# A change to a kernel

A Trainium2 kernel in raw Bass. Each change is traced through the code before it is run; then its result is given, and at the end why.

## The inputs

From the reference program:

~~~python
kernel_name = 'mk_gnn_preln_d4_gnn_r32_ae6f91'
~~~

The reference program's inputs, by name, type and shape:

~~~text
x: float32 [96, 1024]
src: int32 [1536]
dst: int32 [1536]
edge_type_5: int32 [1536]
edge_weight: float32 [1536]
L0_gnn_edge_type_weights: float32 [4]
L0_gnn_wq: float32 [1024, 1024]
L0_gnn_bq: float32 [1024]
L0_gnn_wk: float32 [1024, 1024]
L0_gnn_bk: float32 [1024]
L0_gnn_wv: float32 [1024, 1024]
L0_gnn_bv: float32 [1024]
L0_gnn_wiq: float32 [1024, 1024]
L0_gnn_biq: float32 [1024]
L0_gnn_wik: float32 [1024, 1024]
L0_gnn_bik: float32 [1024]
L0_gnn_wiv: float32 [1024, 1024]
L0_gnn_biv: float32 [1024]
L0_gnn_wo: float32 [1024, 1024]
L0_gnn_bo: float32 [1024]
L1_gnn_bias: float32 [1024]
L2_gnn_W: float32 [1024, 1024]
L2_gnn_b: float32 [1024]
L3_gnn_W1: float32 [1024, 256]
L3_gnn_b1: float32 [256]
L3_gnn_W2: float32 [256, 1024]
L3_gnn_b2: float32 [1024]
~~~

## The kernel

This version passes the check below. Parts that the changes do not touch are left out, as marked.

~~~python
from contextlib import ExitStack
import concourse.bass as bass
from concourse import mybir
N = 96
D = 1024
H = 16
DH = D // H
MID = 256
E = 1536
P = 128
KT = D // P
EC = E // P
HALF = 512
ETYPES = 4
EPS = 1e-5
SCALE = DH ** -0.5
NEG = 1.0e30
TPC = 2
CW = TPC * D
STORED = ["q", "k", "v", "iq", "ik", "iv", "o", "W"]
STATIONARY = ["q", "k", "iq", "ik", "v"]
SPLIT = ["iv", "o", "W"]
CPL = KT // TPC
NCHUNK = len(STORED) * CPL + 2
def chunks_of(name):
    return [(name, i) for i in range(CPL)]
WHOLE = [c for name in STATIONARY for c in chunks_of(name)]
PARTED = [c for name in SPLIT for c in chunks_of(name)] + [("W1", 0), ("W2", 0)]
LOADS = list(WHOLE)
for at, i in ((8, 0), (10, 1), (19, 2), (23, 3)):
    LOADS.insert(at, ("iv", i))
LOADS += PARTED[CPL:]
RAW_RING = 5
SPLIT_RING = 6
WARM_UP = 12
KEEP_BUSY = (3, 6, 4)
ROWS = N + 1
def gnn_kernel(nc, x, weights, bias_t, bias_rows, b1_row, edge_cols, edge_w, edge_rows, type_w, out):
    f32, f32r, bf16, i32 = (mybir.dt.float32, mybir.dt.float32r, mybir.dt.bfloat16, mybir.dt.int32)
    ALU = mybir.AluOpType
    ACT = mybir.ActivationFunctionType
    AX = mybir.AxisListType
    ctx = ExitStack()
    with ctx:
        def sb(name, shape, dt=f32):
            return ctx.enter_context(nc.sbuf_tensor(name, shape, dt))
        def sem(name):
            return ctx.enter_context(nc.semaphore(name))
        raw = sb("raw", [P, RAW_RING, CW])
        w_hi = sb("w_hi", [P, SPLIT_RING, CW], f32r)
        w_lo = sb("w_lo", [P, SPLIT_RING, CW], f32r)
        set_a, set_b = ((sb(f"{n}_hi", [P, KT, N], f32r), sb(f"{n}_lo", [P, KT, N], f32r))
                        for n in ("set_a", "set_b"))
        parts_of = {"v": set_a, "attn": set_b, "ah2": set_a, "ah3": set_b, "ag": set_a}
        h_t = sb("h_t", [P, KT, N])
        q_t = sb("q_t", [P, KT, N])
        k_t = sb("k_t", [P, KT, N])
        z_t = sb("z_t", [P, KT, N])
        xa = sb("xa", [ROWS, D])
        x_hi = sb("x_hi", [ROWS, D], f32r)
        x_lo = sb("x_lo", [ROWS, D], f32r)
        u = sb("u", [N, D])
        arena = sb("arena", [P, 4096])
# ... lines 64 to 69 left out
        probs_t = arena[0:N, 1536:3072].rearrange("p (h m) -> p h m", h=H)
        v2 = arena[0:N, 3072:4096]
        erow_i = arena[0:2, 0:E].bitcast(i32)
        pick_x = sb("pick_x", [ROWS, N], f32r)
# ... lines 74 to 78 left out
        bt = sb("bt", [P, 6, KT])
# ... lines 80 to 101 left out
        ident = sb("ident", [P, P])
# ... lines 103 to 124 left out
        rs = sb("rs", [N, H])
        u1t = sb("u1t", [N, N])
        hid = u[:, 0:MID]
        ps = ctx.enter_context(nc.psum_tensor("ps", [P, 8, HALF], f32))
        def place(h):
            return 4 * (2 * (h // 8) + h % 2) + h % 8 // 2
        def y_ps(i):
            return ps[0:N, 2 * i:2 * i + 2, :]
        def yt_ps(i, b):
            return ps[:, 2 * i + b, 0:4 * N].rearrange("p (k n) -> p k n", k=4)
        PARTS = [(0, MID, MID + HALF), (1, MID + HALF, D), (2, 0, MID)]
        SL = [slice(a, b) for _, a, b in PARTS]
        U_ORDER = (2, 0, 1)
        def part_of(kt):
            return next(n for n, i in enumerate(U_ORDER) if PARTS[i][1] <= kt * P < PARTS[i][2])
        def part_ps(i):
            bank, a, b = PARTS[i]
            return ps[0:N, bank, 0:b - a]
# ... lines 143 to 148 left out
        S = {}
        def ev(name):
            if name not in S:
                S[name] = sem(name)
            return S[name]
        y_slot = {"q": 0, "k": 1, "iq": 0, "ik": 1, "v": 0, "iv": 1}
        block = ctx.enter_context(nc.Block())
        def raw_slot(c):
            return LOADS.index(c) % RAW_RING
        def wait_raw(eng, c):
            eng.wait_ge(raw_in[raw_slot(c)], 16 * (LOADS.index(c) // RAW_RING + 1))
        def split_index(c):
            return PARTED.index(c)
        def released(c):
            name, i = c
            if i == CPL - 1:
                return ev({"iv": "iv_half", "o": "o_part"}[name]), {"iv": 2, "o": 3}[name]
            return parted_used, sum(1 for n, j in PARTED[:split_index(c) + 1] if j < CPL - 1)
        def stored(c):
            name, i = c
            return NCHUNK - 2 + ["W1", "W2"].index(name) if name in ("W1", "W2") else STORED.index(name) * CPL + i
        def columns(tile):
            return slice(0, CW) if tile is None else slice(tile * D, (tile + 1) * D)
        bias_of = {"q": 0, "k": 1, "v": 2, "iq": 3, "ik": 4}
        NCONST = 5 + EC
        @block.sync
        def _(sp_):
            sp_.dma_start(xa[0:N, :], x).then_inc(ev("x_in"), 16)
            for n, c in enumerate(LOADS):
                if n >= RAW_RING:
                    old = LOADS[n - RAW_RING]
                    if old in WHOLE:
                        sp_.wait_ge(whole_used, WHOLE.index(old) + 1)
                    else:
                        sp_.wait_ge(lo_done, TPC * (split_index(old) + 1))
                sp_.dma_start(raw[:, raw_slot(c), :], weights[stored(c)]).then_inc(raw_in[raw_slot(c)], 16)
                if c == ("iq", 1):
                    sp_.wait_ge(ev("x_parts"), 1)
                    for r in (0, 32):
                        sp_.dma_start(b_rows[r:r + 4, :], bias_rows).then_inc(ev("b_in"), 16)
                    sp_.dma_start(b_rows[DH:DH + 1, :], bias_rows[2:3, :]).then_inc(ev("b_in"), 16)
            sp_.wait_ge(ev("result"), 2)
            sp_.dma_start(out[:, MID:D], xa[0:N, MID:D]).then_inc(ev("stored0"), 16)
            sp_.wait_ge(ev("stored0"), 16)
        @block.gpsimd
        def _(pool):
            pool.iota(iota_i[:], pattern=[[1, N]], base=0, channel_multiplier=0).then_inc(consts, 1)
            pool.memset(ident[:], 0.0).then_inc(consts, 1)
            pool.memset(later[:], 1.0).then_inc(consts, 1)
            pool.wait_ge(consts, 3)
            pool.affine_select(out=ident[:], in_=ident[:], compare_op=ALU.not_equal, fill=1.0, base=0,
                               pattern=[[-1, P]], channel_multiplier=1).then_inc(consts, 1)
            pool.affine_select(out=later[:], in_=later[:], compare_op=ALU.is_gt, fill=0.0, base=0,
                               pattern=[[1, P]], channel_multiplier=-1).then_inc(consts, 1)
            for c in range(EC):
                pool.memset(digit[:, c:c + 1], 16.0 ** c).then_inc(consts, 1)
            pool.wait_ge(ev("ecol_f"), 1)
            step = ev("code_step")
            steps = [0]
            def chained(ins):
                steps[0] += 1
                ins.then_inc(step, 1)
                pool.wait_ge(step, steps[0])
            for t in range(ETYPES + 1):
                k = (t - 1) % ETYPES
                dst = code if t == 0 else vtmp
                chained(pool.tensor_scalar(dst[:], ecol[:, 2, :], float(t), 2.0 ** k, ALU.is_equal, ALU.mult))
                if t:
                    chained(pool.tensor_tensor(code[:], code[:], vtmp[:], ALU.add))
            pool.wait_ge(consts, NCONST)
            chained(pool.tensor_tensor(code[:], code[:], digit[:], ALU.mult))
            pool.wait_ge(ev("ew_in"), 16)
            chained(pool.tensor_copy(ew_parts[:, 0, :], ew[:]))
            chained(pool.tensor_tensor(ew_rest[:, 0, :], ew[:], ew_parts[:, 0, :], ALU.subtract))
            chained(pool.tensor_copy(ew_parts[:, 1, :], ew_rest[:, 0, :]))
            chained(pool.tensor_tensor(ew_rest[:, 1, :], ew_rest[:, 0, :], ew_parts[:, 1, :], ALU.subtract))
            chained(pool.tensor_copy(ew_parts[:, 2, :], ew_rest[:, 1, :]))
            pool.wait_ge(ev("onehots"), 2)
            for i in range(3):
                pool.tensor_tensor(src_oh[:, :, 1 + i, :], src_oh[:, :, 0, :],
                                   ew_parts[:, i, :].unsqueeze(2).broadcast_to((P, EC, N)),
                                   ALU.mult).then_inc(ev("edge_rows"), 1)
            pool.wait_ge(ev("last"), 1)
            chained(pool.tensor_tensor(code[:], code[:], n_later[:], ALU.mult))
            pool.tensor_tensor(dst_oh[:, :, 1, :], dst_oh[:, :, 0, :],
                               code[:].unsqueeze(2).broadcast_to((P, EC, N)), ALU.mult).then_inc(ev("edge_rows"), 1)
            pool.wait_ge(ev("present"), 1)
            pool.wait_ge(ev("classes"), 1)
            chained(pool.tensor_copy(cls[:], cls_i[:]))
            chained(pool.tensor_scalar(mask[:], mask[:], 1.0, NEG, ALU.subtract, ALU.mult))
            pool.wait_ge(ev("softplus"), 1)
            for j in range(ETYPES):
                k = (j + 1) % ETYPES
                chained(pool.tensor_scalar(mtmp[:], cls[:], float(j), sp[0:N, k:k + 1], ALU.is_equal, ALU.mult))
                last = pool.tensor_tensor(mask[:], mask[:], mtmp[:], ALU.add)
                if j < ETYPES - 1:
                    chained(last)
            last.then_inc(ev("mask"), 1)
            for b in range(4):
                pool.wait_ge(ev("row_sum"), b + 1)
                pool.tensor_tensor(probs[:, 4 * b:4 * b + 4, :], probs[:, 4 * b:4 * b + 4, :],
                                   rs[:, 4 * b:4 * b + 4].unsqueeze(2).broadcast_to((N, 4, N)),
                                   ALU.mult).then_inc(ev("normalized"), 1)
        @block.scalar
        def _(act):
# ... lines 254 to 259 left out
            act.dma_start(xa[N:ROWS, :], bias_rows[0:1, :]).then_inc(ev("rows_in"), 16)
            act.dma_start(bt[:], bias_t).then_inc(ev("bt_in"), 16)
            act.dma_start(b1[:], b1_row).then_inc(ev("b1_in"), 16)
            def split(c, tile=None):
                i = split_index(c)
                wait_raw(act, c)
                if i >= SPLIT_RING:
                    used, count = released(PARTED[i - SPLIT_RING])
                    act.wait_ge(used, count)
                s = columns(tile)
                act.activation(w_hi[:, i % SPLIT_RING, s], raw[:, raw_slot(c), s], ACT.Copy)\
                   .then_inc(hi_done, TPC if tile is None else 1)
            def leading(name, src, per, blocks):
                for b in blocks:
                    act.wait_ge(ev(f"{name}_t"), b + 1)
                    s = slice(per * b, per * b + per)
                    act.activation(parts_of[name][0][:, s, :], src[:, s, :], ACT.Copy).then_inc(ev(f"{name}_h"), 1)
            def leading_ps(name, tiles, per):
                for b in range(tiles // per):
                    act.wait_ge(ev(f"{name}_mm"), b + 1)
                    act.activation(parts_of[name][0][:, per * b:per * (b + 1), :],
                                   ps[:, 4 + b, 0:per * N].rearrange("p (k n) -> p k n", k=per),
                                   ACT.Copy).then_inc(ev(f"{name}_h"), 1)
            def root(i):
                act.wait_ge(ev(f"mv{i}"), 1)
                act.activation(std[:, i:i + 1], mv[:, i, 1:2], ACT.Sqrt, bias=eps_t[0:N, :]).then_inc(ev(f"std{i}"), 1)
            root(0)
            act.wait_ge(ev("row_in"), 16)
            act.activation(erow, erow_i, ACT.Copy).then_inc(ev("erow"), 1)
            act.wait_ge(ev("tr_h"), 2)
            act.wait_ge(ev("h_t"), 1)
            act.activation(h_t[:, 4:8, :], ps[:, 3, 0:4 * N].rearrange("p (k n) -> p k n", k=4),
                           ACT.Copy).then_inc(ev("h_t"), 1)
            act.wait_ge(ev("neg_abs"), 1)
            act.activation(spb[:], spa[:], ACT.Exp).then_inc(ev("sp_exp"), 1)
            act.wait_ge(ev("sp_exp"), 1)
            act.activation(sp[:], spb[:], ACT.Ln, bias=1.0).then_inc(ev("sp_ln"), 1)
            act.wait_ge(ev("x_in"), 16)
            act.wait_ge(ev("rows_in"), 16)
            act.activation(x_hi[:], xa[:], ACT.Copy).then_inc(ev("x_hi"), 1)
            split(("iv", 0))
            split(("iv", 1))
            act.wait_ge(ev("deg"), 2)
            act.activation(dsq[:], deg[:], ACT.Sqrt).then_inc(ev("dsq"), 1)
            act.wait_ge(ev("dsq"), 1)
            act.activation(table[:], eps_t[:], ACT.Exp).then_inc(ev("tables"), 1)
            act.wait_ge(ev("b_in"), 48)
            act.activation(b_parts[:], b_rows, ACT.Copy).then_inc(ev("b_hi"), 1)
            split(("iv", 2))
            for b in range(4):
                act.wait_ge(ev("row_max"), b + 1)
                for k in range(4):
                    h = 4 * b + k
                    last = act.activation(probs[:, h, :], probs[:, h, :], ACT.Exp, bias=nmx[:, h:h + 1], scale=-1.0,
                                          accum_out=sm[:, h:h + 1])
                last.then_inc(ev("exps"), 1)
            leading("v", z_t, 4, range(2))
            def evacuate_probs(blocks):
                for b in blocks:
                    act.wait_ge(ev("probs_tr"), b + 1)
                    act.activation(probs_t[:, 4 * b:4 * b + 4, :],
                                   ps[0:N, 4 + b, 0:4 * N].rearrange("p (h m) -> p h m", h=4),
                                   ACT.Copy).then_inc(ev("probs_t"), 1)
            evacuate_probs(range(2))
            split(("iv", 3))
            evacuate_probs(range(2, 4))
            split(("o", 0))
            split(("o", 1))
            def evacuate_v2(hf, name):
                act.wait_ge(ev("iv_half"), hf + 1)
                act.activation(v2[:, hf * HALF:(hf + 1) * HALF], y_ps(y_slot["iv"])[:, hf, :],
                               ACT.Copy).then_inc(ev(name), 1)
            evacuate_v2(0, "v2a")
            split(("o", 2))
            leading("attn", z_t, 2, range(2))
            split(("o", 3))
            evacuate_v2(1, "v2b")
            split(("W", 0))
            leading("attn", z_t, 2, range(2, 4))
            split(("W", 1))
            act.wait_ge(ev("tables"), 2)
            act.activation(table[:], eps_t[:], ACT.Sqrt).then_inc(ev("tables"), 1)
            split(("W", 2))
            split(("W", 3))
            root(1)
            act.wait_ge(ev("tr_u1"), 1)
            act.activation(u1t[:], ps[0:N, 4, 0:N], ACT.Copy).then_inc(ev("u1t"), 1)
            root(2)
            leading_ps("ah2", KT, 2)
            split(("W1", 0))
            split(("W2", 0))
            root(3)
            leading_ps("ah3", KT, 2)
            act.wait_ge(ev("hid_mm"), 1)
            for k in range(2):
                s = slice(k * P, (k + 1) * P)
                act.activation(hid[:, s], ps[0:N, 3, s], ACT.Relu).then_inc(ev("hid"), 1)
            leading_ps("ag", 2, 1)
            act.wait_ge(ev("result"), 3)
            act.dma_start(out[:, 0:MID], xa[0:N, 0:MID]).then_inc(ev("stored1"), 16)
            act.wait_ge(ev("stored1"), 16)
        @block.vector
        def _(dve):
            done = sem("dve_chain")
            chain = [0]
            def link(ins):
                chain[0] += 1
                ins.then_inc(done, 1)
                dve.wait_ge(done, chain[0])
            def split(c, tile=None):
                i = split_index(c)
                dve.wait_ge(hi_done, TPC * i + (TPC if tile is None else tile + 1))
                s = columns(tile)
                dve.tensor_tensor(w_lo[:, i % SPLIT_RING, s], raw[:, raw_slot(c), s],
                                  w_hi[:, i % SPLIT_RING, s].bitcast(f32), ALU.subtract)\
                   .then_inc(lo_done, TPC if tile is None else 1)
            def add_bias(name, dst, blocks=(0, 1)):
                for b in blocks:
                    if b == 0:
                        dve.wait_ge(ev(f"{name}_low"), 1)
                    else:
                        dve.wait_ge(whole_used, CPL * (STATIONARY.index(name) + 1))
                    dve.tensor_tensor(dst[:, 4 * b:4 * b + 4, :], yt_ps(y_slot[name], b),
                                      bt[:, bias_of[name], 4 * b:4 * b + 4].unsqueeze(2).broadcast_to((P, 4, N)),
                                      ALU.add).then_inc(ev(f"{name}_t"), 1)
            def rest(name, src, per, blocks):
                for b in blocks:
                    dve.wait_ge(ev(f"{name}_h"), b + 1)
                    s = slice(per * b, per * b + per)
                    hi, lo = parts_of[name]
                    dve.tensor_tensor(lo[:, s, :], src[:, s, :], hi[:, s, :].bitcast(f32),
                                      ALU.subtract).then_inc(ev(f"{name}_l"), 1)
            def rest_ps(name, tiles, per):
                for b in range(tiles // per):
                    s = slice(per * b, per * (b + 1))
                    hi, lo = parts_of[name]
                    dve.wait_ge(ev(f"{name}_h"), b + 1)
                    dve.tensor_tensor(lo[:, s, :], ps[:, 4 + b, 0:per * N].rearrange("p (k n) -> p k n", k=per),
                                      hi[:, s, :].bitcast(f32), ALU.subtract).then_inc(ev(f"{name}_l"), 1)
            def bn(i, seg, xt):
                return dve.bn_stats(stats[:, i, seg, :], xt)
            def aggregate(i, nseg):
                dve.bn_aggr(mv[:, i, :], stats[:, i, 0:nseg, :]).then_inc(ev(f"mv{i}"), 1)
            def reciprocal_std(i):
                dve.wait_ge(ev(f"std{i}"), 1)
                link(dve.reciprocal(rstd[:, i:i + 1], std[:, i:i + 1]))
# ... lines 406 to 419 left out
            for hf in range(2):
                s = slice(hf * HALF, (hf + 1) * HALF)
                if hf:
                    reciprocal_std(0)
                    dve.wait_ge(consts, 5)
                    dve.tensor_scalar(a_s[:], ident[0:N, 0:N], rstd[:, 0:1], None, ALU.mult).then_inc(ev("scale0"), 1)
                dve.tensor_scalar(u[:, s], xa[0:N, s], mv[:, 0, 0:1], 0.0, ALU.subtract, ALU.max).then_inc(ev("h0"), 1)
            def one_hots(oh, k):
                dve.tensor_tensor(oh[:, :, 0, :], iota[:].unsqueeze(1).broadcast_to((P, EC, N)),
                                  ecol[:, k, :].unsqueeze(2).broadcast_to((P, EC, N)),
                                  ALU.is_equal).then_inc(ev("onehots"), 1)
# ... lines 431 to 451 left out
            dve.wait_ge(ev("counted"), EC)
            dve.tensor_scalar(n_later[:], n_later[:], 0.0, None, ALU.is_equal).then_inc(ev("last"), 1)
            dve.wait_ge(ev("sp_ln"), 1)
            link(dve.tensor_scalar(spa[:], tw[:], 0.0, None, ALU.max))
            dve.tensor_tensor(sp[:], sp[:], spa[:], ALU.add).then_inc(ev("softplus"), 1)
            dve.wait_ge(ev("bt_in"), 16)
            add_bias("q", q_t)
            dve.wait_ge(ev("x_hi"), 1)
            dve.tensor_tensor(x_lo[:], xa[:], x_hi[:].bitcast(f32), ALU.subtract).then_inc(ev("x_parts"), 1)
            dve.tensor_tensor(pick_x[:], ident[0:ROWS, 0:N], ident[0:ROWS, N:N + 1].broadcast_to((ROWS, N)),
                              ALU.add).then_inc(ev("x_parts"), 1)
            for i, r in ((0, 1), (1, 3)):
                dve.tensor_tensor(pick_b[:, i, :], ident[0:DH + 1, r:r + 1].broadcast_to((DH + 1, N)),
                                  ident[0:DH + 1, 32 + r:33 + r].broadcast_to((DH + 1, N)),
                                  ALU.add).then_inc(ev("x_parts"), 1)
            split(("iv", 0))
            add_bias("k", k_t)
            dve.wait_ge(ev("graph_mm"), 2)
            dve.tensor_tensor(cnt[:, 0, :], ps[0:N, 5, 0:N], ident[0:N, 0:N], ALU.add).then_inc(ev("cnt0"), 1)
            link(dve.scalar_tensor_tensor(out=cls[:], in0=ident[0:N, 0:N], scalar=0.5, in1=ps[0:N, 5, N:2 * N],
                                          op0=ALU.mult, op1=ALU.max))
            dve.tensor_scalar(mask[:], cls[:], 0.0, None, ALU.is_gt).then_inc(ev("present"), 1)
            dve.tensor_scalar(cls_i[:], cls[:].bitcast(i32), 23, 3, ALU.logical_shift_right, ALU.bitwise_and)\
               .then_inc(ev("classes"), 1)
            dve.tensor_copy(w96t[:], ps[0:N, 6, 0:N]).then_inc(ev("w96t"), 1)
            dve.wait_ge(ev("cnt0"), 1)
            dve.tensor_reduce(deg[:, 0:1], cnt[:, 0, :], AX.X, ALU.add).then_inc(ev("deg"), 1)
            split(("iv", 1))
            dve.wait_ge(ev("cnt_tr"), 1)
            link(dve.tensor_copy(cnt[:, 1, :], ps[0:N, 5, 2 * N:3 * N]))
            dve.tensor_reduce(deg[:, 1:2], cnt[:, 1, :], AX.X, ALU.add).then_inc(ev("deg"), 1)
            dve.wait_ge(ev("dsq"), 1)
            link(dve.reciprocal(dinv[:], dsq[:]))
            for i in range(2):
                dve.tensor_scalar(half_a[:, i, :], cnt[:, i, :], dinv[:, i:i + 1], None,
                                  ALU.mult).then_inc(ev("half_a"), 1)
            add_bias("iq", q2t)
            dve.wait_ge(ev("b_hi"), 1)
            dve.tensor_tensor(b_parts[32:36, :], b_rows[32:36, :], b_parts[32:36, :].bitcast(f32),
                              ALU.subtract).then_inc(ev("b_lo"), 1)
            dve.wait_ge(ev("half_tr"), 2)
            dve.tensor_scalar(a2t[:], ps[0:N, 7, 0:N], dinv[:, 0:1], None, ALU.mult).then_inc(ev("adjacency"), 1)
            dve.tensor_scalar(a3t[:], ps[0:N, 7, N:2 * N], dinv[:, 1:2], None, ALU.mult).then_inc(ev("adjacency"), 1)
            add_bias("ik", k2t)
            dve.wait_ge(ev("row_mm"), 1)
            link(dve.tensor_copy(sum_r[:], ps[0:DH + 1, 2, 0:N]))
            dve.tensor_tensor(sum_r[DH:DH + 1, :], ps[DH:DH + 1, 2, 0:N], sum_r[DH:DH + 1, :].bitcast(f32),
                              ALU.subtract).then_inc(ev("a2_sum"), 1)
            dve.wait_ge(ev("mask"), 1)
            def row_maximum(b):
                s = slice(4 * b, 4 * b + 4)
                dve.wait_ge(ev("scores"), b + 1)
                link(dve.scalar_tensor_tensor(out=probs[:, s, :],
                                              in0=ps[0:N, 4 + b, 0:4 * N].rearrange("p (h m) -> p h m", h=4),
                                              scalar=-SCALE, in1=mask[:].unsqueeze(1).broadcast_to((N, 4, N)),
                                              op0=ALU.mult, op1=ALU.subtract))
                dve.tensor_reduce(nmx[:, s], probs[:, s, :], AX.X, ALU.min).then_inc(ev("row_max"), 1)
            def reciprocal_sum(b):
                s = slice(4 * b, 4 * b + 4)
                dve.wait_ge(ev("exps"), b + 1)
                dve.reciprocal(rs[:, s], sm[:, s]).then_inc(ev("row_sum"), 1)
            for b in range(4):
                row_maximum(b)
            reciprocal_sum(0)
            split(("iv", 2))
            for b in range(1, 4):
                reciprocal_sum(b)
            add_bias("v", z_t, (0,))
            rest("v", z_t, 4, (0,))
            add_bias("v", z_t, (1,))
            rest("v", z_t, 4, (1,))
            split(("iv", 3))
            split(("o", 0))
            split(("o", 1))
            def attention_bias(b):
                s = slice(2 * b, 2 * b + 2)
                dve.wait_ge(ev("attn_mm"), b + 1)
                dve.tensor_tensor(z_t[:, s, :], ps[:, 4 + b, 0:2 * N].rearrange("p (k n) -> p k n", k=2),
                                  bt[:, 5, s].unsqueeze(2).broadcast_to((P, 2, N)), ALU.add).then_inc(ev("attn_t"), 1)
            attention_bias(0)
            attention_bias(1)
            rest("attn", z_t, 2, range(2))
            split(("o", 2))
            split(("o", 3))
            attention_bias(2)
            attention_bias(3)
            rest("attn", z_t, 2, range(2, 4))
            split(("W", 0))
            split(("W", 1))
            for i in range(3):
                dve.wait_ge(ev("o_part"), i + 1)
                bn(1, i, part_ps(i)).then_inc(ev("stats1"), 1)
            dve.wait_ge(ev("stats1"), 3)
# ... lines 545 to 548 left out
            reciprocal_std(1)
            dve.tensor_scalar(a_s[:], ident[0:N, 0:N], rstd[:, 1:2], None, ALU.mult).then_inc(ev("as_l1"), 1)
            for i in range(2):
                dve.wait_ge(ev("l1b_mm"), i + 1)
                bn(2, i, part_ps(i))
            dve.wait_ge(ev("x2"), 1)
            link(bn(2, 2, part_ps(2)))
            def norm_and_scale(i, at, key):
                aggregate(i, 3)
                dve.wait_ge(ev(f"mv{i}"), 1)
                for n, part in enumerate(U_ORDER):
                    if n == 1:
                        reciprocal_std(i)
                        dve.tensor_scalar(a_s[:], at[:], rstd[:, i:i + 1], None, ALU.mult).then_inc(ev(f"as_{key}"), 1)
                    dve.tensor_scalar(u[:, SL[part]], part_ps(part), mv[:, i, 0:1], 0.0, ALU.subtract, ALU.max)\
                       .then_inc(ev(f"u_{key}"), 1)
            norm_and_scale(2, a2t, "ah2")
            rest_ps("ah2", KT, 2)
# ... lines 567 to 572 left out
            rest_ps("ah3", KT, 2)
            split(("W2", 0))
            rest_ps("ag", 2, 1)
# ... lines 576 to 579 left out
        def _(pe):
            def mm(o, l, r, start, stop, shared=False):
                return pe.matmul(o, l, r, start=start, stop=stop, skip_group_check=shared)
            def wait_split(c, tile):
                pe.wait_ge(lo_done, TPC * split_index(c) + tile + 1)
            def operands(c, z):
                i = split_index(c)
                hi = w_hi[:, i % SPLIT_RING, :].rearrange("p (t n) -> p t n", t=TPC)
                lo = w_lo[:, i % SPLIT_RING, :].rearrange("p (t n) -> p t n", t=TPC)
                zh, zl = parts_of[z]
                return [(zh, hi), (zh, lo), (zl, hi)]
            def weights_stay(name, ci, z):
                c = (name, ci)
                wait_raw(pe, c)
                w = raw[:, raw_slot(c), :].rearrange("p (t n) -> p t n", t=TPC)
                def columns_of(ot, t):
                    kt = TPC * ci + t
                    for half in range(2):
                        r = slice(DH * half, DH * half + DH)
                        o = ot * P + DH * half
                        last = mm(ps[r, 2 * y_slot[name] + ot // 4, ot % 4 * N:ot % 4 * N + N], w[:, t, o:o + DH],
                                  z[:, kt, :], kt == 0 and ot % 4 == 0, kt == KT - 1, shared=True)
                    return last
                if ci < CPL - 1:
                    for t in range(TPC):
                        for ot in range(KT):
                            last = columns_of(ot, t)
                else:
                    for ot in range(KT):
                        for t in range(TPC):
                            last = columns_of(ot, t)
                        if ot == KT // 2 - 1:
                            last.then_inc(ev(f"{name}_low"), 1)
                last.then_inc(whole_used, 1)
            def chunk(c, z, outs, first=True, z_lo=None):
                pairs = operands(c, z)
                for t in range(TPC):
                    wait_split(c, t)
                    kt = TPC * c[1] + t
                    for pi, (zp, w) in enumerate(pairs):
                        if z_lo and t == 0 and pi == 2:
                            pe.wait_ge(z_lo, 1)
                        for acc, a, b in outs:
                            last = mm(acc, zp[:, kt, :], w[:, t, a:b], first and kt == 0 and pi == 0, False, shared=True)
                last.then_inc(parted_used, 1)
            def last_chunks(chunks, z, outs, part_done, first=False, between=None, z_ready=None):
                for oi, (acc, a, b) in enumerate(outs):
                    for c in chunks:
                        pairs = operands(c, z)
                        for t in range(TPC):
                            if oi == 0:
                                wait_split(c, t)
                                if z_ready:
                                    pe.wait_ge(z_ready, t + 1)
                            kt = TPC * c[1] + t
                            for pi, (zp, w) in enumerate(pairs):
                                stop = c == chunks[-1] and t == TPC - 1 and pi == len(pairs) - 1
                                last = mm(acc, zp[:, kt, :], w[:, t, a:b], first and kt == 0 and pi == 0, stop, shared=True)
                        if oi == len(outs) - 1 and c != chunks[-1]:
                            last.then_inc(parted_used, 1)
                        if between == (oi, c):
                            attention(range(2))
                    last.then_inc(part_done, 1)
            def keep_busy(n):
                for _ in range(n):
                    mm(ps[:, 6, 0:P], ident[:], ident[:], True, True)
            def pair_of_halves(bank, k, rows, kt):
                for half in range(2):
                    r = slice(DH * half, DH * half + DH)
                    c0 = kt * P + DH * half
                    last = mm(ps[r, bank, k * N:(k + 1) * N], rows[:, c0:c0 + DH], a_s[:], True, True)
                return last
# ... lines 652 to 683 left out
            last.then_inc(ev("graph_mm"), 1)
            pe.wait_ge(ev("q_t"), 2)
            weights_stay("iq", 0, q_t)
            pe.wait_ge(ev("present"), 1)
            pe.transpose(ps[0:N, 5, 2 * N:3 * N], cnt[:, 0, :], ident[0:N, 0:N]).then_inc(ev("cnt_tr"), 1)
            for ci in range(1, CPL):
                weights_stay("iq", ci, q_t)
# ... lines 691 to 694 left out
            for i in range(2):
                pe.transpose(ps[0:N, 7, i * N:(i + 1) * N], half_a[:, i, :], ident[0:N, 0:N]).then_inc(ev("half_tr"), 1)
            for ci in range(2, CPL):
                weights_stay("ik", ci, k_t)
# ... lines 699 to 703 left out
            pe.wait_ge(ev("thirds"), 1)
            mm(ps[0:DH + 1, 2, 0:N], thirds[:], a2t[:], True, True).then_inc(ev("row_mm"), 1)
            for pair in range(2):
                for k in range(4):
# ... lines 708 to 715 left out
            def transpose_probs(banks):
                for b in banks:
                    pe.wait_ge(ev("normalized"), b + 1)
                    for k in range(4):
                        last = pe.transpose(ps[0:N, 4 + b, k * N:(k + 1) * N], probs[:, 4 * b + k, :], ident[0:N, 0:N])
                    last.then_inc(ev("probs_tr"), 1)
            def attention(blocks):
                for b in blocks:
                    pe.wait_ge(ev("v2b" if b >= 2 else "v2a"), 1)
                    pe.wait_ge(ev("probs_t"), 2 * (b // 2) + 2)
                    for k in range(4):
                        h = 4 * b + k
                        r = slice(DH * (h % 2), DH * (h % 2) + DH)
                        c0 = (k // 2) * N
                        last = mm(ps[r, 4 + b, c0:c0 + N], v2[:, h * DH:(h + 1) * DH], probs_t[:, place(h), :], True, True)
                    last.then_inc(ev("attn_mm"), 1)
            transpose_probs(range(2))
            halves = [(y_ps(1)[:, hf, :], hf * HALF, (hf + 1) * HALF) for hf in range(2)]
            pe.wait_ge(ev("v_h"), 1)
            pe.wait_ge(ev("a2_sum"), 1)
            chunk(("iv", 0), "v", halves, z_lo=ev("v_l"))
            transpose_probs(range(2, 4))
            pe.wait_ge(ev("v_l"), 2)
            last_chunks([("iv", i) for i in range(1, CPL)], "v", halves, ev("iv_half"), between=(1, ("iv", 2)))
            def into_parts(rows, of, parts, start=False):
                for i in parts:
                    _, c0, c1 = PARTS[i]
                    last = mm(part_ps(i), rows, of[:, c0:c1], start, False, shared=True)
                return last
            def residual_layer(name, z, blocks, part_done, between=None):
                outs = [(part_ps(i), a, b) for i, (_, a, b) in enumerate(PARTS)]
                for ci in range(CPL - 2):
                    pe.wait_ge(blocks, ci + 1)
                    chunk((name, ci), z, outs, False)
                    if ci == 0 and between:
                        between()
                pe.wait_ge(blocks, CPL)
                last_chunks([(name, 2), (name, 3)], z, outs, part_done)
            pe.wait_ge(ev("x_parts"), 4)
            pe.wait_ge(ev("v2a"), 1)
            into_parts(pick_x[:], x_hi, range(3), start=True)
            into_parts(pick_x[:], x_lo, range(3))
            residual_layer("o", "attn", ev("attn_l"), ev("o_part"), between=lambda: attention(range(2, 4)))
            pe.wait_ge(ev("b_lo"), 1)
            for i in range(2):
                pe.wait_ge(ev("stats1"), i + 1)
                into_parts(pick_b[:, 0, :], b_parts, (i,)).then_inc(ev("l1b_mm"), 1)
            keep_busy(KEEP_BUSY[0])
            pe.wait_ge(ev("u1"), 1)
            into_parts(pick_b[:, 0, :], b_parts, (2,))
            pe.wait_ge(ev("as_l1"), 1)
            mm(ps[0:N, 4, 0:N], u[:, 0:N], a_s[:], True, True).then_inc(ev("tr_u1"), 1)
            pe.wait_ge(ev("u1t"), 1)
            mm(part_ps(2)[:, 0:N], u1t[:], w96t[:], False, False, shared=True).then_inc(ev("x2"), 1)
            keep_busy(KEEP_BUSY[1])
            def aggregation(key):
                pe.wait_ge(ev(f"as_{key}"), 1)
                for b in range(4):
                    for k in range(2):
                        kt = 2 * b + k
                        pe.wait_ge(ev(f"u_{key}"), part_of(kt) + 1)
                        last = pair_of_halves(4 + b, k, u, kt)
                    last.then_inc(ev(f"{key}_mm"), 1)
# ... lines 779 to 787 left out
            for kt in range(KT):
                if kt % 4 == 0:
                    wait_split(("W1", 0), kt // 4)
                if kt % 2 == 0:
                    pe.wait_ge(ev("ah3_l"), kt // 2 + 1)
                s = slice(kt * MID, (kt + 1) * MID)
                hi, lo = w_hi[:, i % SPLIT_RING, s], w_lo[:, i % SPLIT_RING, s]
# ... lines 795 to 799 left out
            for k in range(2):
                pe.wait_ge(ev("hid"), k + 1)
                mm(ps[:, 4 + k, 0:N], hid[:, k * P:(k + 1) * P], a3t[:], True, True).then_inc(ev("ag_mm"), 1)
            last_chunks([("W2", 0)], "ag", [(part_ps(i), a, b) for i, (_, a, b) in enumerate(PARTS)], ev("W2_part"),
                        z_ready=ev("ag_l"))
def kernel(**inputs):
# ... lines 806 to 808 left out
    a = {k: np.asarray(v) for k, v in inputs.items()}
    def chunks(w_kn):
        k, n = w_kn.shape
        return w_kn.reshape(k // (TPC * P), TPC, P, n).transpose(0, 2, 1, 3).reshape(-1, P, TPC * n)
# ... lines 813 to 827 left out
    aps = [nc.dram_tensor(n, v.shape, mybir.dt.from_np(v.dtype), kind="ExternalInput").ap() for n, v in arrays.items()]
    out = nc.dram_tensor("out", (N, D), mybir.dt.float32, kind="ExternalOutput").ap()
# ... lines 830 to 833 left out
~~~

## The check

Each version is built for the chip and then run in the instruction-level simulator with its race detector on. The run must end, and the outputs must be finite and agree with the reference within bounds. A version can fail by a data race, a semaphore race, a deadlock, NaN or inf, wrong values, a read of memory that it has not written, or a refusal by the build. The simulator fills memory that was never written with NaN and refuses most reads of bytes that still belong to an earlier tile.

## Change 1, to the kernel above

~~~diff
--- before.py
+++ after.py
@@ -18,20 +18,17 @@
 TPC = 2
 CW = TPC * D
 STORED = ["q", "k", "v", "iq", "ik", "iv", "o", "W"]
-STATIONARY = ["q", "k", "iq", "ik", "v"]
-SPLIT = ["iv", "o", "W"]
+STATIONARY = ["q", "k", "iq", "ik", "v", "iv"]
+SPLIT = ["o", "W"]
 CPL = KT // TPC
 NCHUNK = len(STORED) * CPL + 2
 def chunks_of(name):
     return [(name, i) for i in range(CPL)]
 WHOLE = [c for name in STATIONARY for c in chunks_of(name)]
 PARTED = [c for name in SPLIT for c in chunks_of(name)] + [("W1", 0), ("W2", 0)]
-LOADS = list(WHOLE)
-for at, i in ((8, 0), (10, 1), (19, 2), (23, 3)):
-    LOADS.insert(at, ("iv", i))
-LOADS += PARTED[CPL:]
-RAW_RING = 5
-SPLIT_RING = 6
+LOADS = WHOLE + PARTED
+RAW_RING = 7
+SPLIT_RING = 5
 WARM_UP = 12
 KEEP_BUSY = (3, 6, 4)
 ROWS = N + 1
@@ -51,7 +48,7 @@
         w_lo = sb("w_lo", [P, SPLIT_RING, CW], f32r)
         set_a, set_b = ((sb(f"{n}_hi", [P, KT, N], f32r), sb(f"{n}_lo", [P, KT, N], f32r))
                         for n in ("set_a", "set_b"))
-        parts_of = {"v": set_a, "attn": set_b, "ah2": set_a, "ah3": set_b, "ag": set_a}
+        parts_of = {"attn": set_b, "ah2": set_a, "ah3": set_b, "ag": set_a}
         h_t = sb("h_t", [P, KT, N])
         q_t = sb("q_t", [P, KT, N])
         k_t = sb("k_t", [P, KT, N])
@@ -128,8 +125,10 @@
         ps = ctx.enter_context(nc.psum_tensor("ps", [P, 8, HALF], f32))
         def place(h):
             return 4 * (2 * (h // 8) + h % 2) + h % 8 // 2
-        def y_ps(i):
-            return ps[0:N, 2 * i:2 * i + 2, :]
+        def v2_ps(b):
+            return ps[0:N, 4 + b, MID:HALF]
+        def v2_heads(b):
+            return v2[:, b * MID:(b + 1) * MID]
         def yt_ps(i, b):
             return ps[:, 2 * i + b, 0:4 * N].rearrange("p (k n) -> p k n", k=4)
         PARTS = [(0, MID, MID + HALF), (1, MID + HALF, D), (2, 0, MID)]
@@ -162,14 +161,14 @@
         def released(c):
             name, i = c
             if i == CPL - 1:
-                return ev({"iv": "iv_half", "o": "o_part"}[name]), {"iv": 2, "o": 3}[name]
+                return ev({"o": "o_part"}[name]), {"o": 3}[name]
             return parted_used, sum(1 for n, j in PARTED[:split_index(c) + 1] if j < CPL - 1)
         def stored(c):
             name, i = c
             return NCHUNK - 2 + ["W1", "W2"].index(name) if name in ("W1", "W2") else STORED.index(name) * CPL + i
         def columns(tile):
             return slice(0, CW) if tile is None else slice(tile * D, (tile + 1) * D)
-        bias_of = {"q": 0, "k": 1, "v": 2, "iq": 3, "ik": 4}
+        bias_of = {"q": 0, "k": 1, "v": 2, "iq": 3, "ik": 4, "iv": 5}
         NCONST = 5 + EC
         @block.sync
         def _(sp_):
@@ -269,11 +268,6 @@
                 s = columns(tile)
                 act.activation(w_hi[:, i % SPLIT_RING, s], raw[:, raw_slot(c), s], ACT.Copy)\
                    .then_inc(hi_done, TPC if tile is None else 1)
-            def leading(name, src, per, blocks):
-                for b in blocks:
-                    act.wait_ge(ev(f"{name}_t"), b + 1)
-                    s = slice(per * b, per * b + per)
-                    act.activation(parts_of[name][0][:, s, :], src[:, s, :], ACT.Copy).then_inc(ev(f"{name}_h"), 1)
             def leading_ps(name, tiles, per):
                 for b in range(tiles // per):
                     act.wait_ge(ev(f"{name}_mm"), b + 1)
@@ -297,15 +291,12 @@
             act.wait_ge(ev("x_in"), 16)
             act.wait_ge(ev("rows_in"), 16)
             act.activation(x_hi[:], xa[:], ACT.Copy).then_inc(ev("x_hi"), 1)
-            split(("iv", 0))
-            split(("iv", 1))
             act.wait_ge(ev("deg"), 2)
             act.activation(dsq[:], deg[:], ACT.Sqrt).then_inc(ev("dsq"), 1)
             act.wait_ge(ev("dsq"), 1)
             act.activation(table[:], eps_t[:], ACT.Exp).then_inc(ev("tables"), 1)
             act.wait_ge(ev("b_in"), 48)
             act.activation(b_parts[:], b_rows, ACT.Copy).then_inc(ev("b_hi"), 1)
-            split(("iv", 2))
             for b in range(4):
                 act.wait_ge(ev("row_max"), b + 1)
                 for k in range(4):
@@ -313,39 +304,29 @@
                     last = act.activation(probs[:, h, :], probs[:, h, :], ACT.Exp, bias=nmx[:, h:h + 1], scale=-1.0,
                                           accum_out=sm[:, h:h + 1])
                 last.then_inc(ev("exps"), 1)
-            leading("v", z_t, 4, range(2))
-            def evacuate_probs(blocks):
-                for b in blocks:
-                    act.wait_ge(ev("probs_tr"), b + 1)
-                    act.activation(probs_t[:, 4 * b:4 * b + 4, :],
-                                   ps[0:N, 4 + b, 0:4 * N].rearrange("p (h m) -> p h m", h=4),
-                                   ACT.Copy).then_inc(ev("probs_t"), 1)
-            evacuate_probs(range(2))
-            split(("iv", 3))
-            evacuate_probs(range(2, 4))
-            split(("o", 0))
-            split(("o", 1))
-            def evacuate_v2(hf, name):
-                act.wait_ge(ev("iv_half"), hf + 1)
-                act.activation(v2[:, hf * HALF:(hf + 1) * HALF], y_ps(y_slot["iv"])[:, hf, :],
-                               ACT.Copy).then_inc(ev(name), 1)
-            evacuate_v2(0, "v2a")
-            split(("o", 2))
-            leading("attn", z_t, 2, range(2))
+            for i in range(3):
+                split(("o", i))
+            for b in range(4):
+                act.wait_ge(ev("probs_tr"), b + 1)
+                act.activation(probs_t[:, 4 * b:4 * b + 4, :],
+                               ps[0:N, 4 + b, 0:4 * N].rearrange("p (h m) -> p h m", h=4),
+                               ACT.Copy).then_inc(ev("probs_t"), 1)
             split(("o", 3))
-            evacuate_v2(1, "v2b")
+            for b in (0, 2):
+                act.wait_ge(ev("v2_tr"), b + 1)
+                act.activation(v2_heads(b), v2_ps(b), ACT.Copy).then_inc(ev(f"v2_{b}"), 1)
+            leading_ps("attn", KT, 2)
             split(("W", 0))
-            leading("attn", z_t, 2, range(2, 4))
             split(("W", 1))
             act.wait_ge(ev("tables"), 2)
             act.activation(table[:], eps_t[:], ACT.Sqrt).then_inc(ev("tables"), 1)
             split(("W", 2))
-            split(("W", 3))
             root(1)
             act.wait_ge(ev("tr_u1"), 1)
             act.activation(u1t[:], ps[0:N, 4, 0:N], ACT.Copy).then_inc(ev("u1t"), 1)
             root(2)
             leading_ps("ah2", KT, 2)
+            split(("W", 3))
             split(("W1", 0))
             split(("W2", 0))
             root(3)
@@ -382,13 +363,6 @@
                     dve.tensor_tensor(dst[:, 4 * b:4 * b + 4, :], yt_ps(y_slot[name], b),
                                       bt[:, bias_of[name], 4 * b:4 * b + 4].unsqueeze(2).broadcast_to((P, 4, N)),
                                       ALU.add).then_inc(ev(f"{name}_t"), 1)
-            def rest(name, src, per, blocks):
-                for b in blocks:
-                    dve.wait_ge(ev(f"{name}_h"), b + 1)
-                    s = slice(per * b, per * b + per)
-                    hi, lo = parts_of[name]
-                    dve.tensor_tensor(lo[:, s, :], src[:, s, :], hi[:, s, :].bitcast(f32),
-                                      ALU.subtract).then_inc(ev(f"{name}_l"), 1)
             def rest_ps(name, tiles, per):
                 for b in range(tiles // per):
                     s = slice(per * b, per * (b + 1))
@@ -464,7 +438,6 @@
                 dve.tensor_tensor(pick_b[:, i, :], ident[0:DH + 1, r:r + 1].broadcast_to((DH + 1, N)),
                                   ident[0:DH + 1, 32 + r:33 + r].broadcast_to((DH + 1, N)),
                                   ALU.add).then_inc(ev("x_parts"), 1)
-            split(("iv", 0))
             add_bias("k", k_t)
             dve.wait_ge(ev("graph_mm"), 2)
             dve.tensor_tensor(cnt[:, 0, :], ps[0:N, 5, 0:N], ident[0:N, 0:N], ALU.add).then_inc(ev("cnt0"), 1)
@@ -476,7 +449,6 @@
             dve.tensor_copy(w96t[:], ps[0:N, 6, 0:N]).then_inc(ev("w96t"), 1)
             dve.wait_ge(ev("cnt0"), 1)
             dve.tensor_reduce(deg[:, 0:1], cnt[:, 0, :], AX.X, ALU.add).then_inc(ev("deg"), 1)
-            split(("iv", 1))
             dve.wait_ge(ev("cnt_tr"), 1)
             link(dve.tensor_copy(cnt[:, 1, :], ps[0:N, 5, 2 * N:3 * N]))
             dve.tensor_reduce(deg[:, 1:2], cnt[:, 1, :], AX.X, ALU.add).then_inc(ev("deg"), 1)
@@ -512,30 +484,17 @@
                 dve.reciprocal(rs[:, s], sm[:, s]).then_inc(ev("row_sum"), 1)
             for b in range(4):
                 row_maximum(b)
-            reciprocal_sum(0)
-            split(("iv", 2))
-            for b in range(1, 4):
+            for b in range(4):
                 reciprocal_sum(b)
-            add_bias("v", z_t, (0,))
-            rest("v", z_t, 4, (0,))
-            add_bias("v", z_t, (1,))
-            rest("v", z_t, 4, (1,))
-            split(("iv", 3))
-            split(("o", 0))
-            split(("o", 1))
-            def attention_bias(b):
-                s = slice(2 * b, 2 * b + 2)
-                dve.wait_ge(ev("attn_mm"), b + 1)
-                dve.tensor_tensor(z_t[:, s, :], ps[:, 4 + b, 0:2 * N].rearrange("p (k n) -> p k n", k=2),
-                                  bt[:, 5, s].unsqueeze(2).broadcast_to((P, 2, N)), ALU.add).then_inc(ev("attn_t"), 1)
-            attention_bias(0)
-            attention_bias(1)
-            rest("attn", z_t, 2, range(2))
-            split(("o", 2))
+            add_bias("v", z_t)
+            for i in range(3):
+                split(("o", i))
+            add_bias("iv", q_t)
+            for b in (1, 3):
+                dve.wait_ge(ev("v2_tr"), b + 1)
+                dve.tensor_copy(v2_heads(b), v2_ps(b)).then_inc(ev(f"v2_{b}"), 1)
+            rest_ps("attn", KT, 2)
             split(("o", 3))
-            attention_bias(2)
-            attention_bias(3)
-            rest("attn", z_t, 2, range(2, 4))
             split(("W", 0))
             split(("W", 1))
             for i in range(3):
@@ -611,18 +570,16 @@
                         if ot == KT // 2 - 1:
                             last.then_inc(ev(f"{name}_low"), 1)
                 last.then_inc(whole_used, 1)
-            def chunk(c, z, outs, first=True, z_lo=None):
+            def chunk(c, z, outs):
                 pairs = operands(c, z)
                 for t in range(TPC):
                     wait_split(c, t)
                     kt = TPC * c[1] + t
                     for pi, (zp, w) in enumerate(pairs):
-                        if z_lo and t == 0 and pi == 2:
-                            pe.wait_ge(z_lo, 1)
                         for acc, a, b in outs:
-                            last = mm(acc, zp[:, kt, :], w[:, t, a:b], first and kt == 0 and pi == 0, False, shared=True)
+                            last = mm(acc, zp[:, kt, :], w[:, t, a:b], False, False, shared=True)
                 last.then_inc(parted_used, 1)
-            def last_chunks(chunks, z, outs, part_done, first=False, between=None, z_ready=None):
+            def last_chunks(chunks, z, outs, part_done, z_ready=None):
                 for oi, (acc, a, b) in enumerate(outs):
                     for c in chunks:
                         pairs = operands(c, z)
@@ -634,11 +591,9 @@
                             kt = TPC * c[1] + t
                             for pi, (zp, w) in enumerate(pairs):
                                 stop = c == chunks[-1] and t == TPC - 1 and pi == len(pairs) - 1
-                                last = mm(acc, zp[:, kt, :], w[:, t, a:b], first and kt == 0 and pi == 0, stop, shared=True)
+                                last = mm(acc, zp[:, kt, :], w[:, t, a:b], False, stop, shared=True)
                         if oi == len(outs) - 1 and c != chunks[-1]:
                             last.then_inc(parted_used, 1)
-                        if between == (oi, c):
-                            attention(range(2))
                     last.then_inc(part_done, 1)
             def keep_busy(n):
                 for _ in range(n):
@@ -721,41 +676,49 @@
                     last.then_inc(ev("probs_tr"), 1)
             def attention(blocks):
                 for b in blocks:
-                    pe.wait_ge(ev("v2b" if b >= 2 else "v2a"), 1)
-                    pe.wait_ge(ev("probs_t"), 2 * (b // 2) + 2)
+                    pe.wait_ge(ev(f"v2_{b}"), 1)
                     for k in range(4):
                         h = 4 * b + k
                         r = slice(DH * (h % 2), DH * (h % 2) + DH)
                         c0 = (k // 2) * N
                         last = mm(ps[r, 4 + b, c0:c0 + N], v2[:, h * DH:(h + 1) * DH], probs_t[:, place(h), :], True, True)
                     last.then_inc(ev("attn_mm"), 1)
-            transpose_probs(range(2))
-            halves = [(y_ps(1)[:, hf, :], hf * HALF, (hf + 1) * HALF) for hf in range(2)]
-            pe.wait_ge(ev("v_h"), 1)
+            pe.wait_ge(ev("v_t"), 1)
             pe.wait_ge(ev("a2_sum"), 1)
-            chunk(("iv", 0), "v", halves, z_lo=ev("v_l"))
-            transpose_probs(range(2, 4))
-            pe.wait_ge(ev("v_l"), 2)
-            last_chunks([("iv", i) for i in range(1, CPL)], "v", halves, ev("iv_half"), between=(1, ("iv", 2)))
+            for ci in range(2):
+                weights_stay("iv", ci, z_t)
+            transpose_probs(range(4))
+            pe.wait_ge(ev("v_t"), 2)
+            for ci in range(2, CPL):
+                weights_stay("iv", ci, z_t)
+            def transpose_v2(blocks):
+                pe.wait_ge(ev("probs_t"), 4)
+                for b in blocks:
+                    pe.wait_ge(ev("iv_t"), b // 2 + 1)
+                    for k in range(2):
+                        last = pe.transpose(v2_ps(b)[:, k * P:(k + 1) * P], q_t[:, 2 * b + k, :], ident[:])
+                    last.then_inc(ev("v2_tr"), 1)
             def into_parts(rows, of, parts, start=False):
                 for i in parts:
                     _, c0, c1 = PARTS[i]
                     last = mm(part_ps(i), rows, of[:, c0:c1], start, False, shared=True)
                 return last
-            def residual_layer(name, z, blocks, part_done, between=None):
+            def residual_layer(name, z, blocks, part_done):
                 outs = [(part_ps(i), a, b) for i, (_, a, b) in enumerate(PARTS)]
                 for ci in range(CPL - 2):
                     pe.wait_ge(blocks, ci + 1)
-                    chunk((name, ci), z, outs, False)
-                    if ci == 0 and between:
-                        between()
+                    chunk((name, ci), z, outs)
                 pe.wait_ge(blocks, CPL)
                 last_chunks([(name, 2), (name, 3)], z, outs, part_done)
             pe.wait_ge(ev("x_parts"), 4)
-            pe.wait_ge(ev("v2a"), 1)
-            into_parts(pick_x[:], x_hi, range(3), start=True)
-            into_parts(pick_x[:], x_lo, range(3))
-            residual_layer("o", "attn", ev("attn_l"), ev("o_part"), between=lambda: attention(range(2, 4)))
+            into_parts(pick_x[:], x_hi, range(2), start=True)
+            transpose_v2(range(2))
+            into_parts(pick_x[:], x_lo, range(2))
+            into_parts(pick_x[:], x_hi, (2,), start=True)
+            into_parts(pick_x[:], x_lo, (2,))
+            transpose_v2(range(2, 4))
+            attention(range(4))
+            residual_layer("o", "attn", ev("attn_l"), ev("o_part"))
             pe.wait_ge(ev("b_lo"), 1)
             for i in range(2):
                 pe.wait_ge(ev("stats1"), i + 1)
~~~

### Trace

1. The hunks in order.
- Constants: "iv" moves from `SPLIT` to `STATIONARY`; `LOADS = WHOLE + PARTED`; `RAW_RING` 5 to 7, `SPLIT_RING` 6 to 5.
- `parts_of` loses "v"; `y_ps` gives way to `v2_ps` (banks 4+b, columns 256:512) and `v2_heads`.
- `released` loses "iv"; `bias_of["iv"] = 5`.
- ACT: iv splits, `leading` and the iv evacuations go; three o splits come before the probs copies; v2 blocks 0 and 2 are copied; `leading_ps("attn", KT, 2)` comes in; `split(("W", 3))` moves after `leading_ps("ah2", ...)`.
- DVE: iv splits, `rest` and `attention_bias` go; `add_bias("iv", q_t)`, v2 blocks 1 and 3, and `rest_ps("attn", ...)` come in.
- PE: `chunk` and `last_chunks` lose `first`, `between` and `z_lo`; iv runs through `weights_stay`; `transpose_v2` is new; attention runs whole before layer o.

2. Space. One `CW` slot is 2048 × 4 = 8192 bytes. `raw` grows by 2 × 8192 = 16384; `w_hi` and `w_lo` shrink by 8192 each. The net is 0 bytes. The list `raw_in` is built in a left-out line, so its length is not visible.

3. Raw ring. `LOADS` has 24 + 10 = 34 entries: q 0-3, k 4-7, iq 8-11, ik 12-15, v 16-19, iv 20-23, o 24-27, W 28-31, W1 32, W2 33. Load 7 (slot 0) waits `whole_used` 1. Load 20 waits for entry 13, value 14. Load 24 (slot 3) waits for v1, value 18, and o0 is awaited at 16·(24//7+1) = 64, which is the fourth load of slot 3 (3, 10, 17, 24). Load 31 waits for entry 24, o0: `lo_done` 2. Load 33 waits for o2: `lo_done` 6. Each reload comes after the last reader, since the DVE subtraction itself follows `hi_done`. A later increment cannot meet an earlier wait, because the refill is gated on the consumer.

4. Split ring. `PARTED` is o0-3, W0-3, W1, W2. Index 5 (W chunk 1) needs `parted_used` 1; index 6 needs 2; index 7 needs 3, which comes from o2 at the last part of `last_chunks`. Index 8 replaces o3 and waits `o_part` 3. Index 9 replaces W0: the first five entries with j < 3 are o0, o1, o2, W0, hence 4. The third increment is o2's and the fourth W0's. These agree.

5. Does the bias DMA after `("iq", 1)` close a cycle, now at index 9 rather than 11? It waits `x_parts` 1, which DVE raises after q and `x_hi`. Those need loads 0-3 and early constants; k is loaded by index 7. No later load is needed.

6. iv matmuls. `yt_ps(1, b)` is banks 2 and 3. Bank 2 held the `row_mm` product; DVE's second read of it raises `a2_sum`, which PE awaits. The bank 3 read of ik comes earlier on DVE's in-order queue. The first iv tiles 0-3 read `z_t` block 0, covered by `v_t` 1; tiles 4-7 follow `v_t` 2. The flag `kt == 0 and ot % 4 == 0` clears bank 2 at ot 0 and bank 3 at ot 4, once for each half of the partitions; other columns find clear bits and overwrite, as the Trainium skill's PSUM page describes for `first_mm`.

7. Does writing `q_t` hurt iq, which read it? `add_bias("iv", q_t)` waits `iv_low`, then `whole_used` 4·6 = 24. Every iq matmul precedes these on PE, whose matmuls complete in program order according to the Trainium skill's tensor engine page. Both halves are written before use: transposes b = 0, 1 need `iv_t` 1 and read tiles 0-3; b = 2, 3 need `iv_t` 2 and read tiles 4-7.

8. Transposes and banks. `v2_ps(b)[:, k*P:(k+1)*P]` is [96, 128] fp32, from `q_t[:, 2*b+k, :]`, [128, 96], with a 128 × 128 fp32 identity: shapes fit. Columns 256:512 overlap old probs columns up to 384, but `probs_t` 4 is awaited first, so all four banks have been evacuated. Block 0 lands in bank 4, block 3 in bank 7. ACT takes 4 and 6 at `v2_tr` 1 and 3; DVE takes 5 and 7 at 2 and 4. While PE writes bank 5, ACT reads bank 4. Attention on bank 4+b starts only at `v2_{b}` 1, after that bank's reader. The dropped `probs_t` wait in `attention` is covered by the one in `transpose_v2`, earlier on PE.

9. Feature order. Block b holds features 256b to 256b+255, heads 4b to 4b+3, matching `v2[:, h * DH:(h + 1) * DH]`. Head 6 is b = 1, k = 2: features 384:448, tile 3, first half; its output goes to rows 0:64, column N, tile 2·1+1 = 3. The bias once added to attention's output is now added to v2. The probabilities are multiplied by `rs`, the reciprocal of their row sum, so each row sums to 1 and the constant passes through unchanged. Values agree up to rounding.

10. Residual parts. Banks 0 and 1 held v; `v_t` 2 is already awaited before the `x_hi` start. Part 2 is bank 2, holding iv's lower half; its start follows `transpose_v2(range(2))`, which waits `iv_t` 1. DVE may still read bank 3 at that moment, a different bank. Each part starts once with `x_hi` and then adds `x_lo`, so no open sum is cleared. Chunks with start False then accumulate.

11. Attention parts. `leading_ps("attn", 8, 2)` reads `ps[:, 4+b, 0:192]` at `attn_mm` b+1. `rest_ps` waits `attn_h` b+1 and raises `attn_l`, four times, as layer o awaits 1, 2 and then 4. All 128 rows are written by the two head parities. The next visible writes to banks 4-7, `keep_busy` and `tr_u1`, follow `attn_l` 4.

12. Cycle test. ACT's o0-o2 need v1-v3 consumed, with no later ACT product. DVE finishes v, splits o0-o2, then waits for iv. PE needs `normalized` 4, given by Pool after the sums, then ends iv. ACT meanwhile copies probs; o3 needs iv0 consumed. PE then waits `probs_t` 4 and `iv_t`, both supplied. DVE's o3 split comes after all attention rests; PE needs it only in `last_chunks`. ACT's W1 wait needs o0 used, which needs `attn_l` 1, already ahead. No cycle appears.

13. Does moving ACT's `split(("W", 3))` behind `ah2` block DVE? The DVE splits of W chunks 2 and 3 are in left-out lines. If chunk 3 stood before `norm_and_scale(2, ...)`, `hi_done` 16 would wait on `ah2_mm`, which waits on DVE. If it stands after `rest_ps("ah2", ...)`, all is ordered. The printed lines show neither place, so this stays an open risk, not a finding. ACT's own side is sound: o2 is used by then, and the three later splits keep index order 7, 8, 9.

14. Removed names. `v_h`, `v_l`, `v2a`, `v2b`, `iv_half` and `attn_t` lose their waits together with their increments in the printed lines. The printed calls of `chunk` and `last_chunks` use the shorter signatures.

15. Weighing. No printed line gives a fault. The riskiest new access is the v2 transpose into banks that held the probs, closed by `pe.wait_ge(ev("probs_t"), 4)`; next is `q_t` reused for iv, closed by `iv_low`. The residual danger is a deadlock over W chunk 3 in left-out lines. The forecast is that the version passes.

Verdict before the run: it passes the check (chance of passing: 82 in 100).

### Result

The version passed the check. It also gave the right result on a Trainium2 chip.

## Why change 1 passed

A near version failed with a data race:

~~~text
PsumBankConflict: PSUM bank conflict (core 0): Activation READ(ps) and the earlier PE WRITE(ps) both use PSUM bank 1, partitions 0-31, and nothing orders them: the earlier instruction is PE instruction #891 and engine Activation is only synchronized with PE instructions through #887.
Prior Instruction I-1544 :  PE Matmult out=[dt.float32@ps_set+512:[[4096, 96], [1, 256]]] in=[dt.float32r@x_lo_set+768:[[1024, 97], [1, 256]], dt.float32r@pick_x_set:[[96, 97], [1, 96]]] start_tensor_calc=False stop_tensor_calc=False tile_size=(128, 128) tile_position=(0, 0) 
[cut]
~~~

From that version to this one:

~~~diff
--- before.py
+++ after.py
@@ -127,5 +127,5 @@
             return 4 * (2 * (h // 8) + h % 2) + h % 8 // 2
         def v2_ps(b):
-            return ps[0:N, b + 1, MID:HALF] if b < 2 else ps[0:N, 3, (b - 2) * MID:(b - 1) * MID]
+            return ps[0:N, 4 + b, MID:HALF]
         def v2_heads(b):
             return v2[:, b * MID:(b + 1) * MID]
@@ -678,5 +678,4 @@
                 for b in blocks:
                     pe.wait_ge(ev(f"v2_{b}"), 1)
-                    pe.wait_ge(ev("probs_t"), 2 * (b // 2) + 2)
                     for k in range(4):
                         h = 4 * b + k
@@ -694,4 +693,5 @@
                 weights_stay("iv", ci, z_t)
             def transpose_v2(blocks):
+                pe.wait_ge(ev("probs_t"), 4)
                 for b in blocks:
                     pe.wait_ge(ev("iv_t"), b // 2 + 1)
~~~

The place most exposed is the v2 transpose's bank. In this version `v2_ps(b)` is `ps[0:N, 4 + b, MID:HALF]`, banks 4 to 7, which held the transposed probs. `pe.wait_ge(ev("probs_t"), 4)` in `transpose_v2` holds PE back until ACT has copied all four banks. PE then writes nothing more in bank 4+b until `attention` has waited `v2_{b}`, raised by the copy that reads that bank. The residual start-up meanwhile writes banks 0, 1 and 2, which no v2 copy reads.

The near version returned `ps[0:N, b + 1, MID:HALF]` for b < 2, so block 0 sat in bank 1 and block 1 in bank 2. After `transpose_v2(range(2))`, PE goes straight on to `into_parts(pick_x[:], x_lo, range(2))`, whose second matmul writes bank 1. The message names that pair: an Activation read and a PE write with `x_lo` and `pick_x` at `ps_set+512`, one bank of 512 fp32 in, 256 columns wide. The read is likely ACT's copy of block 0. The columns differ, but the bank and partitions 0-31 are shared, and the Trainium skill's PSUM page gives bank × quadrant as the rule. ACT was synchronized only through PE #887; the write was #891, with nothing ordering them.

The trace in hindsight. The forecast was right. Step 8 decided it: it set each v2 bank against its reader and found the `probs_t` wait and the `v2_{b}` waits. It did not say outright that `into_parts` stays in banks 0 to 2 while the copies read 4 to 7, though step 10 places those parts. Recounted: 34 loads, o0 awaited at 64, `parted_used` 3 and 4, `hi_done` 16 for W chunk 3; all agree. Step 13 rested on left-out lines, and the pass settles its doubt about a deadlock over W chunk 3. Step 2 left the length of `raw_in` open; the build and run settle that too.

To carry over. When a PSUM result moves to another bank, list every write PE issues to that bank, other columns included, between the producing matmul and the wait on its reader, because ordering is needed per bank × quadrant and disjoint columns do not help.
